# A change to a kernel

A Trainium2 kernel in raw Bass. Each change is traced through the code before it is run; then its result is given, and at the end why.

## The inputs

The reference program's inputs, by name, type and shape:

~~~text
x: float32 [16, 256, 256]
ctx_1024: float32 [16, 256, 256]
L0_xattn_igate_kernel: float32 [768, 8]
L0_xattn_igate_bias: float32 [8]
L0_xattn_fgate_kernel: float32 [768, 8]
L0_xattn_fgate_bias: float32 [8]
L0_xattn_outnorm_weight: float32 [8, 32]
L0_ffn_w12: float32 [8, 1024, 256]
L0_ffn_w3: float32 [8, 256, 512]
L0_ffn_gate_w: float32 [8, 256]
~~~

## The kernel

This version passes the check below. Parts that the changes do not touch are left out, as marked.

~~~python
from contextlib import ExitStack
import numpy as np
import concourse.bass as bass
from concourse import mybir
ALU = mybir.AluOpType
ACT = mybir.ActivationFunctionType
AX = mybir.AxisListType
F32 = mybir.dt.float32
F32R = mybir.dt.float32r
BF16 = mybir.dt.bfloat16
F16 = mybir.dt.float16
I32 = mybir.dt.int32
U32 = mybir.dt.uint32
P = 128
B, S, E = 16, 256, 256
NH, DH = 8, 32
NE, HID = 8, 512
TOPK = 2
NC = S // P
# ... lines 20 to 22 left out
DV = DH + 1
WIDE = 3
# ... lines 25 to 35 stand in the diff
NX = 4
KS = float(DH) ** -0.5
# ... lines 38 to 44 left out
LEAD = 4
# ... lines 46 to 49 left out
def wait(eng, sem, value):
    if isinstance(value, int) and value <= 0:
        return
    eng.wait_ge(sem, value)
class Steps:
    def __init__(self, eng, sem, base):
        self.eng, self.sem, self.base, self.n = eng, sem, base, 0
    def then(self, ins):
        ins.then_inc(self.sem, 1)
        self.n += 1
        self.eng.wait_ge(self.sem, self.base + self.n)
def build(nc, x, ctx, ctxv, ctxT, gkq, gkk, gkv, ibias, fbias, onw, w12T, w3T, gateT, ident, lgc, rmc, trib, iota, pairsT, listT, slots0, floors, out):
# ... lines 62 to 64 left out
    table = nc.dram_tensor("token_table", (ROWS, ROW), F32).ap()
# ... lines 66 to 73 left out
    with ExitStack() as stack:
# ... lines 75 to 80 left out
        bank = [weighs[:, 0, :], weighs[:, 1, :], dots[:, 0, :], dots[:, 1, :]]
# ... lines 82 to 85 left out
        tri = sb("tri", [P, 2, P], BF16)
# ... lines 87 to 91 left out
        index = sb("index", [P, TILES], U32)
# ... lines 93 to 95 left out
        onwb = sb("onwb", [P, NH, DH])
        X = [sb(f"x3_{i}", [P, NC, NH, DH]) for i in range(2)]
        TOT = [sb(f"tot{i}", [P, NC * NH, DV]) for i in range(2)]
        X2N = [sb(f"x2n{i}", [P, NC, E]) for i in range(2)]
        X2T = sb("x2t", [P, NC * NK, P])
        wabs, wden, least, mu, var, z, lnz, sc = (
# ... lines 102 to 107 left out
        SQ = sb("sq", [P, NC * NH, DH])
# ... lines 109 to 143 left out
        a.close()
        r = ExitStack()
# ... lines 146 to 169 stand in the diff
        def pad(name, w):
            sb(name, [P, w], on=f)
# ... lines 172 to 200 left out
        abs_ready, log_ready, g_ready, dcol_ready, cols_psum, cols_ready, fm_ready = sems(
# ... lines 202 to 207 left out
        in3, inv3, inx, x_out, row_out = two("in3"), two("inv3"), two("inx"), two("x_out"), two("row_out")
# ... lines 209 to 212 left out
        o0_taken, o1_taken, post_steps, cen_ready, sq_ready = sems(
            "o0_taken", "o1_taken", "post_steps", "cen_ready", "sq_ready")
        z_ready, z_log, nb_ready, sc_ready, mix_steps, x2_ready = sems(
            "z_ready", "z_log", "nb_ready", "sc_ready", "mix_steps", "x2_ready")
        late_steps, var3_log, rstd3, x2n_ready = sems("late_steps", "var3_log", "rstd3", "x2n_ready")
        x2t_psum, x2t_ready, score_psum, score_ready = sems(
            "x2t_psum", "x2t_ready", "score_psum", "score_ready")
        route_consts, slots_in, r_steps, r_diff, r_exp, r_ones, r_ranks, rank_taken = sems(
            "route_consts", "slots_in", "r_steps", "r_diff", "r_exp", "r_ones", "r_ranks", "rank_taken")
        slots_ready, pairs_ready, placed, row_ready, list_in, list_psum, tables, may_add = sems(
            "slots_ready", "pairs_ready", "placed", "row_ready", "list_in", "list_psum", "tables", "may_add")
        y_added, w3_in = two("y_added"), two("w3_in")
        xg_in = [sem(f"xg_in_{i}") for i in range(NX)]
        xt_psum, xh_ready, xl_ready, up_ready, sg_ready, hd_ready = sems(
            "xt_psum", "xh_ready", "xl_ready", "up_ready", "sg_ready", "hd_ready")
# ... lines 228 to 234 stand in the diff
            with eng.Fori(UNROLLED // NX, TILES // NX) as it:
                for x in range(NX):
                    step(it * NX + x, x)
            for x in range(NX):
                step(TILES // NX * NX + x, x)
        def has(b, back):
            return 0 <= b - back < B
# ... lines 242 to 256 left out
        def group(g):
            lo, hi = GROUPS[g]
            return NC * lo, NC * (hi - lo), TOPK * NC * lo
        def three_parts(eng, ops, src, rows_, counter, base_, lo, hi):
            for q in range(lo, hi):
                from_ = src[rows_, :] if q == 0 else rest[rows_, 0, q - 1, :]
# ... lines 263 to 270 left out
        def _(sp):
# ... lines 272 to 375 left out
            def load_w3(j, i):
                wait(sp, w3l_ready, j - 1)
                e = sp.value_load(etab[0:1, bass.ds(j, 1)], min_val=0, max_val=NE - 1)
                sp.dma_start(W3[i][:], w3T[:, bass.ds(e * (KH * E), KH * E)]).then_inc(w3_in[i], 16)
            def order(j, o):
                at = sp.value_load(clear[0:1, bass.ds(j, 1)], min_val=16, max_val=16 * TILES)
                sp.wait_ge(y_added[1 - o], at)
                sp.sem_inc(may_add, 1)
# ... lines 384 to 386 left out
            sp.wait_ge(tables, 1)
            load_w3(0, 0)
# ... lines 389 to 395 stand in the diff
                    sp.sem_inc(may_add, 1)
                elif j < 3:
                    sp.wait_ge(y_added[1 - j % 2], 16)
# ... lines 399 to 404 stand in the diff
                    order(it * 2 + o, o)
            for j in range((TILES - 2) // 2 * 2, TILES):
# ... lines 407 to 409 left out
            for i in range(2):
                sp.wait_ge(x_out[i], 16 * (B // 2))
                sp.wait_ge(row_out[i], 16 * (B // 2))
        @block.scalar
        def _(act):
# ... lines 415 to 485 left out
            def near(b):
                act.wait_ge(pv_group, NC * b + 1)
                wait(act, x2_ready, b - 1)
                nc.scalar.copy(TOT[b % 2][:, 0:NH, :].rearrange("p h d -> p (h d)"),
                               bank[4][:, 0:NH * DV]).then_inc(o0_taken, 1)
            def state(b, i):
                act.wait_ge(kv_psum, b + 1)
                wait(act, inter_ready, b - 1)
                for j in range(HG):
                    lo, hi = j * DH, (j + 1) * DH
                    kv = bank[6][lo:hi, 0:NG * HG * DV].rearrange("p (n j d) -> p n j d", n=NG, j=HG)
                    nc.scalar.mul(KVB[i][lo:hi, :, j, :], kv[:, :, j, :], KS).then_inc(kvb_ready, 1)
            def turned(b):
# ... lines 499 to 507 stand in the diff
            def head_scales(b):
                act.wait_ge(z_ready, b + 1)
# ... lines 510 to 512 left out
                nc.scalar.activation(sc[:], lnz[:], ACT.Exp, scale=-0.5).then_inc(sc_ready, 1)
            def normal_rows(b):
# ... lines 515 to 520 stand in the diff
                ins.then_inc(x2n_ready, 1)
            def store_rows(b):
                i = b % 2
                act.wait_ge(x2n_ready, b + 1)
                act.dma_start(out_t[b], X[i][:].rearrange("p c h d -> p c (h d)")).then_inc(x_out[i], 16)
                act.dma_start(table_t[b], X2N[i][:]).then_inc(row_out[i], 16)
# ... lines 527 to 547 left out
            def odds(g):
                nt = group(g)[1]
                act.wait_ge(r_diff, g + 1)
                nc.scalar.activation(ex[:, 0:nt], diff[:, 0:nt], ACT.Exp).then_inc(r_exp, 1)
            weights(0, 0)
            for b in range(B):
# ... lines 554 to 557 left out
                if has(b, 3):
                    turned(b - 3)
                weights(b, 1)
# ... lines 561 to 586 stand in the diff
                if b == B - 1:
# ... lines 588 to 590 left out
            def expert(j, x):
# ... lines 592 to 608 left out
                    nc.scalar.copy(W3H[i][:], W3[i][:]).then_inc(w3h_ready, 1)
# ... lines 610 to 618 stand in the diff
                    row_scales(B - 2)
# ... lines 620 to 630 left out
                if j == 7:
                    turned(B - 1)
                if j == 9:
# ... lines 634 to 639 stand in the diff
        @block.vector
        def _(dve):
# ... lines 642 to 648 left out
            v.tensor_tensor(gc[:], gk[:], gv[:], ALU.add).then_inc(gc_ready, 1)
# ... lines 650 to 669 left out
            def preactivation(part):
                rows_ = (AHEAD, REST)[part]
                st = Steps(dve, pair_dve, 1 + K2 * part)
# ... lines 673 to 684 left out
            def maxima(part):
                rows_ = (AHEAD, REST)[part]
                st = Steps(dve, pair_dve, 1 + K2 * part)
# ... lines 688 to 692 left out
            def columns(part, from_):
                lo, hi = ((0, LEAD * NH), (LEAD * NH, B * NH))[part]
# ... lines 695 to 712 left out
            routing = Steps(dve, r_steps, 0)
            J, DUMMY, E32 = listc[:, 0:1], listc[:, 1:2], listc[:, 2:2 + NE]
            def te(t, nt):
                return t[:, 0:nt * NE].rearrange("p (t e) -> p t e", e=NE)
            def experts(nt):
                return io[:].unsqueeze(1).broadcast_to([P, nt, NE])
            def largest(g, k):
                c0, nt, _ = group(g)
                src = te(s2, nt) if k else scores[:, c0:c0 + nt, :]
                best = (m1, m2)[k]
                onehot = te(oh[:, k * nt * NE:(k + 1) * nt * NE], nt)
                def over_e(t):
                    return t[:, 0:nt].unsqueeze(2).broadcast_to([P, nt, NE])
                if k == 0:
# ... lines 727 to 735 stand in the diff
                c0, nt, _ = group(g)
                W = nt * NE
                v.tensor_tensor(diff[:, 0:nt], m2[:, 0:nt], m1[:, 0:nt], ALU.subtract).then_inc(r_diff, 1)
                routing.then(v.tensor_tensor(abf[:, 0:W], oh[:, 0:W], oh[:, W:2 * W], ALU.add))
                routing.then(v.tensor_reduce(fresh[:], te(abf, nt).rearrange("p t e -> p e t"), AX.X, ALU.add))
                if g:
# ... lines 742 to 755 stand in the diff
                routing.then(v.tensor_reduce(slotf[:, 0:TOPK * nt],
                                             prod[:, 0:2 * W].rearrange("p (t e) -> p t e", e=NE), AX.X, ALU.add))
                v.tensor_copy(slot[:, k0:k0 + TOPK * nt], slotf[:, 0:TOPK * nt]).then_inc(slots_ready, 1)
            def chances(g):
                _, nt, k0 = group(g)
                dve.wait_ge(r_exp, g + 1)
                if g == 0:
                    dve.wait_ge(route_consts, 48)
                routing.then(v.tensor_scalar(den2[:, 0:nt], ex[:, 0:nt], 1.0, None, ALU.add))
# ... lines 765 to 789 stand in the diff
                routing.then(v.tensor_reduce(rowf[:], sel[:], AX.X, ALU.add))
# ... lines 791 to 802 stand in the diff
                routing.then(v.tensor_copy(crow[0:1, 0:m], from_[0:1, 2 * w:2 * w + m]))
                routing.then(v.tensor_scalar(etab[0:1, lo:hi], crow[0:1, 0:m], float(NE - 1), None, ALU.min))
                routing.then(v.tensor_tensor(turns[0:1, 1:m], crow[0:1, 1:m], crow[0:1, 0:m - 1], ALU.not_equal))
                v.scalar_tensor_tensor(clear[0:1, lo:hi], turns[0:1, 0:m], 16.0, floor16[0:1, lo:hi],
                                       ALU.mult, ALU.add).then_inc(tables, 1)
            K3 = 5
            def heads(t):
                return t[:].unsqueeze(2).broadcast_to([P, NC * NH, DH])
# ... lines 811 to 818 left out
            def far(b):
                tot_ = TOT[b % 2]
                st = Steps(dve, post_steps, K3 * b)
# ... lines 822 to 830 left out
            def centre(b):
                tot_ = TOT[b % 2]
                vals = tot_[:, :, 0:DH]
                st = Steps(dve, post_steps, K3 * b + 1)
                dve.wait_ge(o1_taken, b + 1)
# ... lines 836 to 843 left out
                dve.sem_inc(cen_ready, 1)
                st.then(v.scalar_tensor_tensor(least[:], wden[:], HEAD_EPS, wden[:], ALU.mult, ALU.mult))
# ... lines 846 to 855 stand in the diff
                v.scalar_tensor_tensor(nb3[:], mv3[:, :, 0], -1.0, rs3[:], ALU.mult, ALU.mult).then_inc(nb_ready, 1)
            def take_scores(b, from_):
                dve.wait_ge(score_psum, b + 1)
                v.tensor_copy(scores[:, b * NC:(b + 1) * NC, :], from_.rearrange("p (c e) -> p c e", c=NC)
                              ).then_inc(score_ready, 1)
            def free_low(s):
                n = 2 * s + 1
                dve.wait_ge(free_hi, 2 * s + 2)
                v.tensor_tensor(flat_l[:, (W1 + n) * HID:(W1 + n + 1) * HID], room(flat_l, W1 + n, HID),
                                room(flat_h, W1 + n, HID), ALU.subtract).then_inc(free_lo, 1)
            def last_low(b):
# ... lines 867 to 872 stand in the diff
                i = b % 2
                if has(b, 1):
                    far(b - 1)
# ... lines 876 to 897 stand in the diff
                if b == 0:
# ... lines 899 to 907 stand in the diff
                    take_scores(b - 3, SCORES)
# ... lines 909 to 914 stand in the diff
                dve.wait_ge(xh_ready, j + 1)
                wait(dve, up_ready, 2 * (j - 1))
                v.tensor_tensor(XL[i][:].rearrange("p k s -> p (k s)"), bank[4][:, 0:E],
                                XH[i][:].bitcast(F32).rearrange("p k s -> p (k s)"),
                                ALU.subtract).then_inc(xl_ready, 1)
            def expert(j, i):
# ... lines 921 to 932 left out
                if up:
# ... lines 934 to 936 left out
                    v.tensor_tensor(HD[i][:], SG[i][:], bank[2 * i + 1][:], ALU.mult).then_inc(hd_ready, 1)
                if ahead:
                    low(j + 1, o)
                if down:
                    dve.wait_ge(y_psum, j)
                    wait(dve, y_added[o], 8 * (j - 1 - o))
                    v.tensor_scalar(YS[o][:], bank[6][:, 0:E], prob[:, j - 1:j], None, ALU.mult).then_inc(ys_ready, 1)
                if up:
                    dve.wait_ge(w3h_ready, j + 1)
                    wait(dve, y_psum, j - 1)
                    v.tensor_tensor(W3L[i][:], W3[i][:], W3H[i][:].bitcast(F32),
                                    ALU.subtract).then_inc(w3l_ready, 1)
                remains(j)
# ... lines 950 to 987 stand in the diff
        def _(pool):
            q = nc.gpsimd
            def low(piece, src, count):
                pool.wait_ge(w_hi, count)
                at = bass.ds(piece * HID, HID)
                q.tensor_tensor(flat_l[:, at], src, flat_h[:, at].bitcast(F32), ALU.subtract).then_inc(w_lo, 1)
            def load_w(piece, i, count):
                wait(pool, w_lo, count)
                pool.sem_inc(pool_carrier, 1)
                q.dma_start(wst[i][:], w12T[:, bass.ds(piece * HID, HID)]).then_inc(wst_in[i], 16)
            def gate_rests(part):
                rows_ = (AHEAD, REST)[part]
                pool.wait_ge(g_there, part + 1)
                pool.sem_inc(g_rest, 1)
# ... lines 1002 to 1030 left out
            def weighted(b, i):
                pool.wait_ge(inv3[i], loaded(b, i, LOADSV))
                wait(pool, kv_psum, b - 1)
                q.tensor_tensor(VW[i][:], AUG[i][:, 0],
                                cols[:, 0, bass.ds(b * NH, NH)].unsqueeze(2).broadcast_to([P, NH, DV]),
                                ALU.mult).then_inc(vw_ready, 1)
            def mix(b):
                i = b % 2
                parts_ = [TOT[i][:, c * NH:(c + 1) * NH, 0:DH] for c in range(NC)]
                pool.wait_ge(sc_ready, b + 1)
                for c in range(NC):
                    q.tensor_tensor(parts_[c], parts_[c], sc[:, c * NH:(c + 1) * NH].unsqueeze(2)
                                    .broadcast_to([P, NH, DH]), ALU.mult).then_inc(mix_steps, 1)
                for c in range(NC):
                    pool.wait_ge(mix_steps, 2 * NC * b + c + 1)
                    if c == NC - 1:
                        pool.sem_inc(y_done, 1)
                    q.tensor_tensor(parts_[c], parts_[c], onwb[:], ALU.mult).then_inc(mix_steps, 1)
                pool.wait_ge(inx[i], 8 * (b - i) + 16)
                for c in range(NC):
                    pool.wait_ge(mix_steps, 2 * NC * b + NC + c + 1)
                    ins = q.tensor_tensor(X[i][:, c], X[i][:, c], parts_[c], ALU.add)
                ins.then_inc(x2_ready, 1)
            def place(g, lo, hi):
                k0 = group(g)[2]
                pool.wait_ge(slots_ready, g + 1)
                pool.wait_ge(pairs_ready, g + 1)
                for k in range(k0 + lo, k0 + hi):
# ... lines 1059 to 1067 stand in the diff
            weighted(0, 0)
            for b in range(B):
                if b == B - 1:
# ... lines 1071 to 1076 stand in the diff
                                accum_op=ALU.add).then_inc(added[1 - b % 2], 16)
                if FREE_AT < b <= FREE_AT + FREE_STEPS:
                    n = 2 * (b - 1 - FREE_AT)
                    pool.wait_ge(free_minus, b - FREE_AT)
                    q.dma_start(flat_l[:, (W1 + n) * HID:(W1 + n + 1) * HID], minus2[:],
# ... lines 1082 to 1143 stand in the diff
        def _(pe):
            mm = nc.tensor.matmul
# ... lines 1146 to 1206 left out
            def values(b, i, c):
# ... lines 1208 to 1213 left out
                for h in range(NH):
# ... lines 1215 to 1217 left out
                    from_ = (hg * 2 + j % 2) * P
# ... lines 1219 to 1221 left out
            def turn_rows(b):
                pe.wait_ge(x2n_ready, b + 1)
                pe.wait_ge(o1_taken, min(b + 3, B))
                wait(pe, x2t_ready, b)
                for n in range(NC * NK):
                    ins = nc.tensor.transpose(bank[7][:, n * P:(n + 1) * P],
                                              X2N[b % 2][:, n // NK, n % NK * P:(n % NK + 1) * P], id_f[:])
                ins.then_inc(x2t_psum, 1)
            def route(b, to, at):
                pe.wait_ge(x2t_ready, b + 1)
                wait(pe, score_ready, b)
# ... lines 1233 to 1237 left out
            def ranks(g, to):
                _, nt, _ = group(g)
                W = nt * NE
                pe.wait_ge(r_ones, g + 1)
                mm(to[:, 0:W], tri[:, 0, :], abf[:, 0:W], start=True, stop=False)
                if g:
                    mm(to[:, 0:W].rearrange("p (t e) -> p t e", e=NE), tri[:, 1, :],
# ... lines 1245 to 1253 stand in the diff
                    nc.tensor.transpose(to[:, c * w:(c + 1) * w], listed[0:w, :, c], id_f[0:w, 0:w])
                nc.tensor.transpose(to[0:1, 2 * w:3 * w], cnt[0:w, 0:1], id_f[0:w, 0:w]).then_inc(list_psum, 1)
# ... lines 1256 to 1258 left out
            for b in range(B):
# ... lines 1260 to 1262 left out
                wait(pe, score_ready, b - 3)
                wait(pe, kvb_ready, HG * b)
                for n in range(NG):
# ... lines 1266 to 1272 stand in the diff
                if has(b, 3):
                    turn_rows(b - 3)
                if b == 2:
                    pe.wait_ge(o1_taken, 2)
                    columns(1, bank[7])
                exponents(b, i, 1)
                values(b, i, 0)
# ... lines 1280 to 1285 stand in the diff
                wait(pe, x2t_ready, b - 2)
                wait(pe, o1_taken, b)
                for n in range(NG):
                    ins = mm(bank[7][:, n * HG * DV:(n + 1) * HG * DV], kept(flat_h, b)[:, n, P:S],
# ... lines 1290 to 1296 stand in the diff
                if b + 1 < B:
                    exponents(b + 1, o, 0)
                values(b, i, 1)
            def rows(j, x):
                pe.wait_ge(xg_in[x], (16 // NX) * (j - x) + 16)
# ... lines 1302 to 1305 left out
            def expert(j, x):
                i, o = x % 2, 1 - x % 2
                up, ahead, down = stages(j)
                def half_up(half):
                    acc = bank[2 * i + half][:]
                    for k in range(NK):
                        wh = w12h[:, bass.ds(e, 1), k, half * HID:(half + 1) * HID].rearrange("p a h -> p (a h)")
                        wl = w12l[:, bass.ds(e, 1), k, half * HID:(half + 1) * HID].rearrange("p a h -> p (a h)")
                        mm(acc, XH[i][:, k, :], wl, start=(k == 0), stop=False)
# ... lines 1315 to 1321 stand in the diff
                    pe.wait_ge(xl_ready, j + 1)
                    wait(pe, hd_ready, j - 1)
# ... lines 1324 to 1334 left out
                if ahead:
                    rows(j + 1, (x + 1) % NX)
                if down:
# ... lines 1338 to 1343 stand in the diff
                        mm(acc, HTH[o][:, k, :], W3H[o][:, k * E:(k + 1) * E], start=False, stop=False)
                    pe.wait_ge(htl_ready, j)
                    for k in range(KH):
                        ins = mm(acc, HTL[o][:, k, :], W3H[o][:, k * E:(k + 1) * E], start=False, stop=(k == KH - 1))
                    ins.then_inc(y_psum, 1)
# ... lines 1349 to 1360 stand in the diff
                    turn_rows(B - 2)
                if j == 5:
                    route(B - 2, bank[7], 0)
                if j == 7:
                    pe.wait_ge(score_ready, B - 1)
                    turn_rows(B - 1)
                if j == 8:
# ... lines 1368 to 1377 stand in the diff
            rows(0, 0)
            pe.wait_ge(w_lo, W1)
            for i in range(2):
                pe.wait_ge(added[i], ADDED[i])
# ... lines 1382 to 1387 stand in the diff
           L0_xattn_fgate_bias, L0_xattn_outnorm_weight, L0_ffn_w12, L0_ffn_w3, L0_ffn_gate_w):
# ... lines 1389 to 1444 left out
~~~

## The check

Each version is built for the chip and then run in the instruction-level simulator with its race detector on. The run must end, and the outputs must be finite and agree with the reference within bounds. A version can fail by a data race, a semaphore race, a deadlock, NaN or inf, wrong values, a read of memory that it has not written, or a refusal by the build. The simulator fills memory that was never written with NaN and refuses most reads of bytes that still belong to an earlier tile.

## Change 1, to the kernel above

~~~diff
--- before.py
+++ after.py
@@ -25,11 +25,13 @@
 N = B * S
 NT = N // P
 TILES = (N * TOPK + NE * (P - 1)) // P
-CUT = B // 2
-FIRST = (CUT * S * TOPK - NE * (P - 1) + P - 1) // P
-GROUPS = ((0, 3), (3, 6), (6, CUT), (CUT, 12), (12, B))
-MOST = NC * 4 * NE
-LISTS = ((0, FIRST, 32), (FIRST, TILES, 64))
+GROUPS = ((0, 3), (3, 7), (7, 12), (12, B))
+MOST = NC * 5 * NE
+CUTS = (7, 12, B)
+FULL = [-(-(c * S * TOPK - NE * (P - 1)) // P) for c in CUTS[:2]]
+LISTS = ((0, FULL[0]), (FULL[0], FULL[1]), (FULL[1], TILES))
+LANES = 32
+TOTALS = 96
 ROWS = N + 2 * P
 ROW = E
 KH = HID // P
@@ -146,24 +148,25 @@
         minus2 = sb("minus2", [P, HID], on=r)
         def rt(name, w, dt=F32):
             return sb(name, [P, w], dt, on=r)
-        m1, m2, first, diff, ex, den2 = (rt(n, NC * 4) for n in ("m1", "m2", "first", "diff", "ex", "den2"))
-        ta, tb, s2 = (rt(n, MOST) for n in ("ta", "tb", "s2"))
+        m1, m2, first, diff, ex, den2 = (rt(n, NC * 5) for n in ("m1", "m2", "first", "diff", "ex", "den2"))
+        ta, s2 = (rt(n, MOST) for n in ("ta", "s2"))
         oh, prod = rt("oh", TOPK * MOST), rt("prod", TOPK * MOST)
         abf = rt("abf", MOST, BF16)
         fresh = rt("fresh", NE)
         seen = [rt(f"seen{i}", NE, BF16) for i in range(2)]
-        slotf = rt("slotf", TOPK * NC * 4)
+        slotf = rt("slotf", TOPK * NC * 5)
         slot = rt("slot", TOPK * NT, U32)
         pairs = sb("pairs", [P, TOPK * NT, 2], on=r)
         listed = sb("listed", [P, P, 2], on=r)
         listc = rt("listc", NE + 2)
         nei, neb = rt("nei", NE, I32), rt("neb", NE, I32)
         nef, done, toff, still = (rt(n, NE) for n in ("nef", "done", "toff", "still"))
+        now = rt("now", NE)
         base, offs, dlt, sel, ge = rt("base", NE + 1), rt("offs", NE + 2), rt("dlt", NE + 1), rt("sel", NE + 1), rt("ge", NE)
         rowf, cnt = rt("rowf", 1), rt("cnt", 1)
-        rowid = rt("rowid", 2, U32)
+        rowid = rt("rowid", len(LISTS), U32)
         zer = rt("zer", NE)
-        crow, turns, floor16 = rt("crow", TILES), rt("turns", TILES), rt("floor16", TILES)
+        crow, turns, floor16 = rt("crow", LANES), rt("turns", LANES), rt("floor16", TILES)
         r.close()
         early.close()
         f = ExitStack()
@@ -228,7 +231,7 @@
         ht_psum, hth_ready, htl_ready, y_psum, ys_ready = sems(
             "ht_psum", "hth_ready", "htl_ready", "y_psum", "ys_ready")
         w3h_ready, w3l_ready = sems("w3h_ready", "w3l_ready")
-        UNROLLED = 28
+        UNROLLED = 36
         def expert_tiles(eng, step):
             for j in range(UNROLLED):
                 step(j, j % NX)
@@ -389,7 +392,7 @@
             load_w3(1, 1)
             load_rows(B - 1, 1)
             for j in range(UNROLLED):
-                if j + 2 == FIRST:
+                if j + 2 == FULL[0]:
                     sp.wait_ge(tables, 2)
                 load_w3(j + 2, j % 2)
                 if j == 0:
@@ -399,6 +402,7 @@
                     sp.sem_inc(may_add, 1)
                 else:
                     order(j, j % 2)
+            sp.wait_ge(tables, 3)
             with sp.Fori(UNROLLED // 2, (TILES - 2) // 2) as it:
                 for o in range(2):
                     load_w3(it * 2 + o + 2, o)
@@ -499,9 +503,10 @@
                 act.wait_ge(x2t_psum, b + 1)
                 wait(act, score_psum, b)
                 nc.scalar.copy(X2T[:].rearrange("p k s -> p (k s)"), bank[7][:]).then_inc(x2t_ready, 1)
-            def squares(b, to):
+            def squares(b):
                 act.wait_ge(cen_ready, b + 1)
-                nc.scalar.activation(to, TOT[b % 2][:, :, 0:DH], ACT.Square).then_inc(sq_ready, 1)
+                wait(act, z_ready, b)
+                nc.scalar.activation(SQ[:], TOT[b % 2][:, :, 0:DH], ACT.Square).then_inc(sq_ready, 1)
             def row_scales(b):
                 act.wait_ge(late_steps, 2 * NC * (b + 1))
                 power(rs3[:], lnv3[:], mv3[:, :, 1], 0, var3_log, b + 1, rstd3)
@@ -515,6 +520,7 @@
                 i = b % 2
                 act.wait_ge(nb_ready, b + 1)
                 wait(act, row_out[i], 8 * (b - i))
+                wait(act, x2t_psum, b - 1)
                 for c in range(NC):
                     ins = nc.scalar.activation(X2N[i][:, c, :], X[i][:, c].rearrange("p h d -> p (h d)"),
                                                ACT.Identity, bias=nb3[:, c:c + 1], scale=rs3[:, c:c + 1])
@@ -561,26 +567,23 @@
                 if b == 0:
                     forget(1)
                 if has(b, 1):
-                    wait(act, row_out[1 - i], 8 * (b - 2 + i))
-                    wait(act, x2t_psum, b - 2)
-                    squares(b - 1, X2N[1 - i][:].rearrange("p c (h d) -> p (c h) d", h=NH))
-                if has(b, 2):
-                    row_scales(b - 2)
-                for gr, (lo, hi) in enumerate(GROUPS[:-1]):
-                    if b == hi + 3:
-                        odds(gr)
+                    squares(b - 1)
                 if b + 1 < B:
                     weights(b + 1, 0)
                 if has(b, 1):
                     head_scales(b - 1)
                 if has(b, 2):
-                    normal_rows(b - 2)
+                    row_scales(b - 2)
+                for gr, (lo, hi) in enumerate(GROUPS[:-1]):
+                    if b == hi + 4:
+                        odds(gr)
                 if b == 1:
                     gate_parts(1, 0, 2)
                     decays(1)
                     gate_parts(1, 2, 3)
                 if has(b, 2):
                     piece_high(b - 2, piece_hi if b - 2 < B - SOLO else last_hi)
+                    normal_rows(b - 2)
                     store_rows(b - 2)
                     if b - 2 < B - SOLO:
                         piece_minus(b - 2)
@@ -610,9 +613,10 @@
                 if isinstance(j, int):
                     remains(j)
             def remains(j):
+                if j == 0:
+                    turned(B - 3)
                 if j == 1:
-                    turned(B - 3)
-                    squares(B - 1, SQ[:])
+                    squares(B - 1)
                 if j in (2, 5, 9):
                     nc.scalar.preload_act_table_set("natural_log_exp_and_others")
                 if j == 2:
@@ -634,6 +638,7 @@
                     odds(len(GROUPS) - 1)
             near(B - 1)
             piece_high(B - 1, last_hi)
+            odds(2)
             act.wait_ge(xt_psum, 1)
             nc.scalar.copy(XH[0][:].rearrange("p k s -> p (k s)"), bank[4][:, 0:E]).then_inc(xh_ready, 1)
             expert_tiles(act, expert)
@@ -727,9 +732,9 @@
                     dve.wait_ge(score_ready, GROUPS[g][1])
                 routing.then(v.tensor_reduce(best[:, 0:nt], src, AX.X, ALU.max))
                 routing.then(v.tensor_tensor(te(ta, nt), src, over_e(best), ALU.is_equal))
-                routing.then(v.scalar_tensor_tensor(te(tb, nt), te(ta, nt), float(-NE), experts(nt), ALU.mult, ALU.add))
-                routing.then(v.tensor_reduce(first[:, 0:nt], te(tb, nt), AX.X, ALU.min))
-                routing.then(v.tensor_tensor(onehot, te(tb, nt), over_e(first), ALU.is_equal))
+                routing.then(v.scalar_tensor_tensor(te(ta, nt), te(ta, nt), float(-NE), experts(nt), ALU.mult, ALU.add))
+                routing.then(v.tensor_reduce(first[:, 0:nt], te(ta, nt), AX.X, ALU.min))
+                routing.then(v.tensor_tensor(onehot, te(ta, nt), over_e(first), ALU.is_equal))
                 if k == 0:
                     routing.then(v.scalar_tensor_tensor(te(s2, nt), onehot, -3.0e38, src, ALU.mult, ALU.add))
             def chosen(g):
@@ -742,14 +747,19 @@
                     v.tensor_tensor(seen[g % 2][:], fresh[:], seen[1 - g % 2][:], ALU.add).then_inc(r_ones, 1)
                 else:
                     v.tensor_copy(seen[0][:], fresh[:]).then_inc(r_ones, 1)
-            def slots(g, from_):
+            def take_ranks(g, from_):
                 _, nt, k0 = group(g)
                 W = nt * NE
                 dve.wait_ge(r_ranks, g + 1)
+                if g:
+                    more = float(P - 1) if g == len(GROUPS) - 1 else 0.0
+                    routing.then(v.tensor_scalar(nei[:], from_[:, TOTALS:TOTALS + NE], more, None, ALU.add))
                 routing.then(v.scalar_tensor_tensor(te(ta, nt), experts(nt), float(N),
                                                     from_[:, 0:W].rearrange("p (t e) -> p t e", e=NE), ALU.mult, ALU.add))
-                if g not in (2, len(GROUPS) - 1):
-                    dve.sem_inc(rank_taken, 1)
+                dve.sem_inc(rank_taken, 1)
+            def slots(g):
+                _, nt, k0 = group(g)
+                W = nt * NE
                 routing.then(v.tensor_tensor(prod[:, 0:2 * W].rearrange("p (k w) -> p k w", k=TOPK),
                                              oh[:, 0:2 * W].rearrange("p (k w) -> p k w", k=TOPK),
                                              ta[:, 0:W].unsqueeze(1).broadcast_to([P, TOPK, W]), ALU.mult))
@@ -765,25 +775,20 @@
                 routing.then(v.reciprocal(pairs[:, k0:k0 + nt, 1], den2[:, 0:nt]))
                 v.tensor_tensor(pairs[:, k0 + nt:k0 + 2 * nt, 1], ex[:, 0:nt], pairs[:, k0:k0 + nt, 1],
                                 ALU.mult).then_inc(pairs_ready, 1)
-            def counts(ph, totals):
+            def counts(ph):
                 if ph == 0:
                     routing.then(v.memset(zer[:], 0.0))
+                    routing.then(v.memset(done[:], 0.0))
                     routing.then(v.memset(base[:, 0:1], 0.0))
                     routing.then(v.memset(offs[:, 0:1], 0.0))
                     routing.then(v.memset(turns[:], 1.0))
                     routing.then(v.tensor_copy(offs[:, NE + 1:NE + 2], DUMMY))
-                    routing.then(v.tensor_copy(nei[:], totals))
-                else:
-                    routing.then(v.tensor_scalar(nei[:], totals, float(P - 1), None, ALU.add))
-                dve.sem_inc(rank_taken, 1)
                 routing.then(v.tensor_scalar(neb[:], nei[:], 7, None, ALU.arith_shift_right))
                 routing.then(v.tensor_copy(nef[:], neb[:]))
-                if ph:
-                    routing.then(v.tensor_tensor(still[:], nef[:], done[:], ALU.subtract))
-                    routing.then(v.tensor_tensor(toff[:], E32, done[:], ALU.add))
-                n_, start = (still, toff[:]) if ph else (nef, E32)
-                routing.then(v.tensor_tensor_scan(base[:, 1:], n_[:], zer[:], 0.0, ALU.add, ALU.add))
-                routing.then(v.tensor_tensor(offs[:, 1:NE + 1], start, base[:, 0:NE], ALU.subtract))
+                routing.then(v.tensor_tensor(still[:], nef[:], done[:], ALU.subtract))
+                routing.then(v.tensor_tensor(toff[:], E32, done[:], ALU.add))
+                routing.then(v.tensor_tensor_scan(base[:, 1:], still[:], zer[:], 0.0, ALU.add, ALU.add))
+                routing.then(v.tensor_tensor(offs[:, 1:NE + 1], toff[:], base[:, 0:NE], ALU.subtract))
                 routing.then(v.tensor_tensor(dlt[:], offs[:, 1:], offs[:, 0:NE + 1], ALU.subtract))
             def list_rows(ph):
                 routing.then(v.scalar_tensor_tensor(sel[:], base[:], J, dlt[:], ALU.is_le, ALU.mult))
@@ -791,12 +796,14 @@
                 v.tensor_tensor(rowid[:, ph:ph + 1], rowf[:], J, ALU.add).then_inc(row_ready, 1)
                 routing.then(v.tensor_scalar(ge[:], base[:, 1:], J, None, ALU.is_le))
                 v.tensor_reduce(cnt[:], ge[:], AX.X, ALU.add).then_inc(row_ready, 1)
-                if ph == 0:
-                    routing.then(v.tensor_scalar(done[:], base[:, 0:NE], -1.0, float(FIRST), ALU.mult, ALU.add))
-                    routing.then(v.scalar_tensor_tensor(done[:], done[:], 0.0, nef[:], ALU.max, ALU.min))
+                if ph < len(LISTS) - 1:
+                    lo, hi = LISTS[ph]
+                    routing.then(v.tensor_scalar(now[:], base[:, 0:NE], -1.0, float(hi - lo), ALU.mult, ALU.add))
+                    routing.then(v.scalar_tensor_tensor(now[:], now[:], 0.0, still[:], ALU.max, ALU.min))
+                    routing.then(v.tensor_tensor(done[:], done[:], now[:], ALU.add))
             def take_list(ph, from_):
-                lo, hi, w = LISTS[ph]
-                m = hi - lo
+                lo, hi = LISTS[ph]
+                m, w = hi - lo, LANES
                 dve.wait_ge(list_psum, ph + 1)
                 routing.then(v.tensor_copy(index[:, lo:hi], from_[:, 0:m]))
                 routing.then(v.tensor_copy(prob[:, lo:hi], from_[:, w:w + m]))
@@ -846,10 +853,10 @@
             def row_statistics(b):
                 dve.wait_ge(x2_ready, b + 1)
                 statistics(late_steps, b, X[b % 2][:].rearrange("p c h d -> p c (h d)"), st3, mv3)
-            def variances(b, from_):
+            def variances(b):
                 st = Steps(dve, post_steps, K3 * b + 4)
                 dve.wait_ge(sq_ready, b + 1)
-                st.then(v.tensor_reduce(var[:], from_, AX.X, ALU.add))
+                st.then(v.tensor_reduce(var[:], SQ[:], AX.X, ALU.add))
                 v.scalar_tensor_tensor(z[:], var[:], 1.0 / DH, least[:], ALU.mult, ALU.add).then_inc(z_ready, 1)
             def row_means(b):
                 dve.wait_ge(rstd3, b + 1)
@@ -867,6 +874,16 @@
                 dve.wait_ge(last_hi, b - (B - SOLO) + 1)
                 v.tensor_tensor(kept(flat_l, b).bitcast(F32R), kept(flat_l, b), kept(flat_h, b),
                                 ALU.subtract).then_inc(last_lo, 1)
+            def mix(b):
+                tot_ = TOT[b % 2][:, :, 0:DH]
+                dve.wait_ge(sc_ready, b + 1)
+                routing.then(v.tensor_tensor(tot_, tot_, heads(sc), ALU.mult))
+                routing.then(v.tensor_tensor(tot_.rearrange("p (c h) d -> p c h d", c=NC),
+                                             tot_.rearrange("p (c h) d -> p c h d", c=NC),
+                                             onwb[:].unsqueeze(1).broadcast_to([P, NC, NH, DH]), ALU.mult))
+                dve.wait_ge(inx[b % 2], 16 * (B // 2))
+                rows_ = X[b % 2][:].rearrange("p c h d -> p (c h) d")
+                v.tensor_tensor(rows_, rows_, tot_, ALU.add).then_inc(x2_ready, 1)
             RANKS = bank[6][:, 384:512]
             SCORES = bank[6][:, NH * DV:NH * DV + NC * NE]
             for b in range(B):
@@ -876,22 +893,11 @@
                 combine(b, 0)
                 if b == 2:
                     columns(1, bank[7])
-                for gr, (lo, hi) in enumerate(GROUPS[:-1]):
-                    if b == hi + 3:
-                        largest(gr, 1)
-                        chosen(gr)
                 if has(b, 1):
                     centre(b - 1)
-                for gr, (lo, hi) in enumerate(GROUPS[:3]):
+                for gr, (lo, hi) in enumerate(GROUPS[:-1]):
                     if b == hi + 4:
-                        slots(gr, RANKS)
-                        chances(gr)
-                        if gr == 2:
-                            counts(0, RANKS[:, 64:64 + NE])
-                if b == GROUPS[2][1] + 5:
-                    list_rows(0)
-                if has(b, 2):
-                    row_statistics(b - 2)
+                        take_ranks(gr, RANKS)
                 combine(b, 1)
                 if b == B - 1:
                     take_list(0, RANKS)
@@ -899,9 +905,9 @@
                     preactivation(1)
                     maxima(1)
                 if has(b, 1):
-                    variances(b - 1, X2N[1 - i][:].rearrange("p c (h d) -> p (c h) d", h=NH))
+                    variances(b - 1)
                 if has(b, 2):
-                    row_means(b - 2)
+                    row_statistics(b - 2)
                 if b == 1:
                     three_parts(dve, v, negM, REST, m_parts, 2 * PARTS - 1, 0, PARTS)
                 if has(b, 3) and b < B - 1:
@@ -909,6 +915,20 @@
                 for gr, (lo, hi) in enumerate(GROUPS[:-1]):
                     if b == hi + 2:
                         largest(gr, 0)
+                    if b == hi + 3:
+                        largest(gr, 1)
+                        chosen(gr)
+                    if b == hi + 4 and b < B - 1:
+                        slots(gr)
+                if has(b, 2):
+                    row_means(b - 2)
+                for gr in range(2):
+                    if b == GROUPS[gr][1] + 4:
+                        chances(gr)
+                if b == GROUPS[1][1] + 5:
+                    counts(0)
+                if b == GROUPS[1][1] + 6:
+                    list_rows(0)
                 if FREE_AT < b <= FREE_AT + FREE_STEPS:
                     free_low(b - FREE_AT - 1)
             def low(j, i):
@@ -950,38 +970,48 @@
             FINAL = bank[7][:, 384:512]
             def remains(j):
                 if j == 0:
-                    slots(3, FINAL)
+                    slots(2)
+                    chances(2)
                     centre(B - 1)
                 if j == 1:
-                    chances(3)
+                    take_scores(B - 3, bank[7][:, 0:NC * NE])
                     row_statistics(B - 2)
                 if j == 2:
-                    take_scores(B - 3, bank[7][:, 0:NC * NE])
-                    variances(B - 1, SQ[:])
+                    variances(B - 1)
+                    counts(1)
+                if j == 3:
+                    mix(B - 1)
+                if j == 4:
+                    row_statistics(B - 1)
                 if j == 5:
                     take_scores(B - 2, bank[7][:, 0:NC * NE])
-                    row_statistics(B - 1)
+                    list_rows(1)
                 if j == 8:
                     take_scores(B - 1, bank[7][:, 0:NC * NE])
-                    largest(4, 0)
+                    largest(3, 0)
                 if j == 9:
-                    largest(4, 1)
-                    chosen(4)
+                    largest(3, 1)
+                    chosen(3)
                 if j == 10:
-                    slots(4, FINAL)
-                    chances(4)
+                    take_ranks(3, FINAL)
+                    slots(3)
                 if j == 11:
-                    counts(1, FINAL[:, 64:64 + NE])
-                if j == 12:
-                    list_rows(1)
+                    chances(3)
+                if j == 16:
+                    take_list(1, bank[7])
+                if j == 20:
+                    counts(2)
                 if j == 21:
-                    take_list(1, bank[7])
+                    list_rows(2)
+                if j == 33:
+                    take_list(2, bank[7])
             last_low(B - 3)
             last_low(B - 2)
             take_scores(B - 4, SCORES)
             last_low(B - 1)
+            low(0, 0)
             far(B - 1)
-            low(0, 0)
+            take_ranks(2, RANKS)
             for j in range(TILES + 1):
                 expert(j, j % 2)
         @block.gpsimd
@@ -1059,9 +1089,9 @@
                     q.indirect_dma_start(out=places, out_offset=bass.IndirectOffsetOnAxis(ap=slot[:, k:k + 1], axis=0),
                                          in_=pairs[:, k, :], in_offset=None).then_inc(placed, 16)
             def fetch_list(ph):
-                w = LISTS[ph][2]
+                w = LANES
                 pool.wait_ge(row_ready, 2 * ph + 2)
-                pool.wait_ge(placed, 16 * TOPK * NT // 2 * (ph + 1))
+                pool.wait_ge(placed, 16 * TOPK * NC * CUTS[ph])
                 q.indirect_dma_start(out=listed[0:w].rearrange("p s c -> p (s c)"), out_offset=None, in_=place_rows,
                                      in_offset=bass.IndirectOffsetOnAxis(ap=rowid[0:w, ph:ph + 1], axis=0)
                                      ).then_inc(list_in, 16)
@@ -1071,6 +1101,10 @@
                     fetch_list(0)
                 if has(b, 2):
                     mix(b - 2)
+                if has(b + 1, 0):
+                    if b == LEAD - 1:
+                        pool.wait_ge(cols_ready, 2)
+                    weighted(b + 1, 1 - b % 2)
                 if has(b, 3):
                     pool.wait_ge(minus_ready, b - 2)
                     q.dma_start(flat_l[:, (b - 3 + KEPT) * HID:(b - 2 + KEPT) * HID], minus[1 - b % 2][:],
@@ -1082,62 +1116,67 @@
                                 accum_op=ALU.add).then_inc(free_added, 16)
                 if b == 1:
                     gate_rests(1)
-                if b == LEAD - 1:
-                    pool.wait_ge(cols_ready, 2)
-                if has(b + 1, 0):
-                    weighted(b + 1, 1 - b % 2)
                 if b == 8:
                     pool.wait_ge(slots_in, 16)
                 if b in (8, 9, 10):
                     place(0, 4 * (b - 8), 4 * (b - 7))
-                if b in (11, 12):
-                    place(1, 6 * (b - 11), 6 * (b - 10))
-                if b == 13:
-                    place(2, 0, 5)
+                if b == 11:
+                    place(1, 0, 2)
+                if b in (12, 13):
+                    place(1, 5 * b - 58, 5 * b - 53)
                 if b == 14:
-                    place(2, 5, 8)
+                    place(1, 12, 16)
+            def seen_rows(j):
+                for cut, (lo, hi) in zip(CUTS[:2], LISTS):
+                    if j < hi:
+                        return cut * S
+                return ROWS
             def gather(j):
                 x = j % NX
                 wait(pool, xt_psum, j - NX + 1)
                 q.indirect_dma_start(out=XG[x][:], out_offset=None,
-                                     in_=table[0:CUT * S, :] if j < FIRST else table,
+                                     in_=table[0:seen_rows(j), :],
                                      in_offset=bass.IndirectOffsetOnAxis(ap=index[:, j:j + 1], axis=0)
                                      ).then_inc(xg_in[x], 16)
             def add(j):
                 o = j % 2
                 pool.wait_ge(ys_ready, j + 1)
                 pool.wait_ge(may_add, j + 1)
-                q.indirect_dma_start(out=out[0:CUT * S, :] if j < FIRST else out, out_offset=bass.IndirectOffsetOnAxis(ap=index[:, j:j + 1], axis=0),
+                q.indirect_dma_start(out=out[0:seen_rows(j), :], out_offset=bass.IndirectOffsetOnAxis(ap=index[:, j:j + 1], axis=0),
                                      in_=YS[o][:], in_offset=None, compute_op=ALU.add).then_inc(y_added[o], 16)
             pool.wait_ge(tables, 1)
-            for i in range(2):
-                pool.wait_ge(x_out[i], 8 * CUT)
-                pool.wait_ge(row_out[i], 8 * CUT)
             pool.wait_ge(zero_out, 64)
             pool.wait_ge(s_ready, 2 * NG * (B - 1))
+            for i in range(2):
+                pool.wait_ge(x_out[i], 16 * (CUTS[1] // 2))
+                pool.wait_ge(row_out[i], 16 * (CUTS[1] // 2))
             for j in range(NX - 1):
                 gather(j)
             mix(B - 2)
             for j in range(TILES + 1):
-                if j + NX - 1 == FIRST:
+                if j + NX - 1 == FULL[0]:
                     pool.wait_ge(tables, 2)
+                if j + NX - 1 == FULL[1]:
+                    pool.wait_ge(tables, 3)
                     for i in range(2):
                         pool.wait_ge(x_out[i], 16 * (B // 2))
                         pool.wait_ge(row_out[i], 16 * (B // 2))
                 if j + NX - 1 < TILES:
                     gather(j + NX - 1)
-                if j == 3:
-                    mix(B - 1)
                 if j >= 1:
                     add(j - 1)
-                if j in (1, 2):
-                    place(3, 2 * (j - 1), 2 * j)
-                if 4 <= j < 10:
-                    place(3, 2 * (j - 2), 2 * (j - 1))
-                if 11 <= j < 19:
-                    place(4, 2 * (j - 11), 2 * (j - 10))
-                if j == 19:
+                if j == 0:
+                    place(2, 0, 4)
+                if 1 <= j < 4:
+                    place(2, 2 * j + 2, 2 * j + 4)
+                if 4 <= j < 14:
+                    place(2, j + 6, j + 7)
+                if j == 14:
                     fetch_list(1)
+                if 15 <= j < 31:
+                    place(3, j - 15, j - 14)
+                if j == 31:
+                    fetch_list(2)
             for o in range(2):
                 pool.wait_ge(y_added[o], 16 * ((TILES + 1 - o) // 2))
         @block.tensor
@@ -1245,9 +1284,9 @@
                        seen[1 - g % 2][:].unsqueeze(1).broadcast_to([P, nt, NE]), start=False, stop=False)
                 for s in range(1, nt):
                     mm(to[:, s * NE:W], tri[:, 1, :], abf[:, 0:W - s * NE], start=False, stop=(s == nt - 1))
-                mm(to[:, 64:64 + NE], tri[:, 1, :], seen[g % 2][:], start=True, stop=True).then_inc(r_ranks, 1)
+                mm(to[:, TOTALS:TOTALS + NE], tri[:, 1, :], seen[g % 2][:], start=True, stop=True).then_inc(r_ranks, 1)
             def turn_list(ph, to):
-                w = LISTS[ph][2]
+                w = LANES
                 pe.wait_ge(list_in, 16 * (ph + 1))
                 pe.wait_ge(row_ready, 2 * ph + 2)
                 for c in range(2):
@@ -1266,7 +1305,7 @@
                     ins = mm(bank[6][:, n * HG * DV:(n + 1) * HG * DV], KN[i][:, n * P:(n + 1) * P],
                              VW[i][:, n * HG:(n + 1) * HG, :], start=True, stop=True)
                 ins.then_inc(kv_psum, 1)
-                for gr, (lo, hi) in enumerate(GROUPS[:3]):
+                for gr, (lo, hi) in enumerate(GROUPS[:-1]):
                     if b == hi + 4:
                         pe.wait_ge(kvb_ready, HG * (b + 1))
                         ranks(gr, bank[6][:, 384:512])
@@ -1280,6 +1319,7 @@
                 scores_(b, i, 1)
                 pe.wait_ge(kvb_ready, HG * (b + 1))
                 if b == B - 1:
+                    pe.wait_ge(rank_taken, 2)
                     turn_list(0, bank[6][:, 384:512])
                 if b == 2:
                     pe.wait_ge(cols_ready, 2)
@@ -1290,7 +1330,7 @@
                              KVB[i][:, n].rearrange("p j d -> p (j d)"), start=True, stop=True)
                 ins.then_inc(inter_ready, 1)
                 if has(b, 3) and b < B - 1:
-                    for gr, (lo, hi) in enumerate(GROUPS[:3]):
+                    for gr, (lo, hi) in enumerate(GROUPS[:-1]):
                         if b >= hi + 4:
                             wait(pe, rank_taken, gr + 1)
                     route(b - 3, bank[6], NH * DV)
@@ -1315,7 +1355,7 @@
                         mm(acc, XL[i][:, k, :], wh, start=False, stop=False)
                         ins = mm(acc, XH[i][:, k, :], wh, start=False, stop=(k == NK - 1))
                     ins.then_inc(up_ready, 1)
-                if isinstance(j, int) and j == FIRST:
+                if isinstance(j, int) and j == FULL[0]:
                     pe.wait_ge(tables, 2)
                 if up:
                     e = pe.value_load(etab[0:1, bass.ds(j, 1)], min_val=0, max_val=NE - 1)
@@ -1338,6 +1378,8 @@
                     acc = bank[6][:, 0:E]
                     pe.wait_ge(hth_ready, j)
                     pe.wait_ge(w3l_ready, j)
+                    if isinstance(j, int) and j == 1:
+                        pe.wait_ge(rank_taken, 3)
                     wait(pe, ys_ready, j - 1)
                     for k in range(KH):
                         mm(acc, HTH[o][:, k, :], W3L[o][:, k * E:(k + 1) * E], start=(k == 0), stop=False)
@@ -1349,12 +1391,8 @@
             FINAL = bank[7][:, 384:512]
             def remains(j):
                 if j == 0:
-                    pe.wait_ge(o1_taken, B)
-                    ranks(3, FINAL)
+                    turn_rows(B - 3)
                 if j == 1:
-                    pe.wait_ge(rank_taken, 4)
-                    turn_rows(B - 3)
-                if j == 2:
                     route(B - 3, bank[7], 0)
                 if j == 4:
                     pe.wait_ge(score_ready, B - 2)
@@ -1368,10 +1406,15 @@
                     route(B - 1, bank[7], 0)
                 if j == 10:
                     pe.wait_ge(score_ready, B)
-                    ranks(4, FINAL)
-                if j == 21:
-                    pe.wait_ge(rank_taken, 5)
+                    ranks(3, FINAL)
+                if j == 16:
+                    pe.wait_ge(rank_taken, 4)
                     turn_list(1, bank[7])
+                if j == 33:
+                    pe.wait_ge(tables, 2)
+                    turn_list(2, bank[7])
+                if j == UNROLLED - 1:
+                    pe.wait_ge(tables, 3)
             pe.wait_ge(tables, 1)
             route(B - 4, bank[6], NH * DV)
             pe.wait_ge(o0_taken, B)
@@ -1382,6 +1425,8 @@
             pe.wait_ge(free_added, 16 * FREE_STEPS)
             pe.wait_ge(free_lo, FREE_STEPS)
             pe.wait_ge(last_lo, SOLO)
+            pe.wait_ge(score_ready, B - 3)
+            ranks(2, bank[6][:, 384:512])
             expert_tiles(pe, expert)
 _OUT = (ROWS, E)
 def kernel(x, ctx_1024, L0_xattn_igate_kernel, L0_xattn_igate_bias, L0_xattn_fgate_kernel,
~~~

### Trace

1. Hunks in order.
- Constants: GROUPS of 3, 4, 5, 4 batches; CUTS 7/12/16; three LISTS; LANES 32; TOTALS 96.
- Routing tiles resized, `tb` dropped, `now` added, `crow`/`turns` cut to 32.
- UNROLLED 36. SP: `tables` waits 2 and 3.
- ACT: `squares` into SQ, `normal_rows` waits `x2t_psum`, `odds` at hi+4, `odds(2)` in the prologue.
- DVE: `slots` split into `take_ranks`/`slots`, `counts` generalised, `done` accumulated, `mix` added, loop and remains reordered.
- Pool: `weighted` earlier, places respread, `fetch_list` three times, `seen_rows`, mix(B-1) gone.
- PE: totals at column 96, `ranks(2)` in bank 6 after the loop, lists 1 and 2 in bank 7.

2. Numbers. TILES = 9208//128 = 71. FULL[0] = ceil(2568/128) = 21 and FULL[1] = ceil(5128/128) = 41, so the lists hold 21, 20 and 30 tiles, all under 32. After 7 batches at least 20.06 full tiles exist, hence 21; after 12, 41. The last list holds at most 71-41 = 30. `Fori(9, 17)` covers 36..67 and the tail 68..71, making TILES+1 = 72 steps. SP's `Fori(18, 34)` starts at 36 also. The counts agree.

3. Space. The largest group is 10 columns, MOST = 80. `ta`/`tb`/`s2` fall from 768 to 640 bytes, `oh`/`prod` grow by 256, `abf` by 32, the six small ones by 48, `slotf` by 16, `now` by 32, `rowid` by 4; `crow`/`turns` fall by 312. By plain byte sum the region shrinks slightly.

4. Do ranks and totals collide? W is at most 80, totals take 96..103 of a 128-column window ending at 512. The totals matmul has `start=True`, which clears the bank's written bits, as the Trainium skill's PSUM page says, but data stays and the rank group has already ended. No loss.

5. Groups in DVE order. g0: `largest` b=5, after take_scores(2) makes `score_ready` 3; `chosen` b=6; take_ranks, slots, chances b=7. g1: b=9, 10, 11. g2: b=14 (take_scores(11) gives 12), chosen b=15, take_ranks after the loop, slots at j=0. Can `ta` be overwritten between take_ranks and slots? At b=7 and b=11 no other group's `largest` runs; after the loop only `expert(0)` comes between. `oh` is rewritten only at b=9, 14 and j=8. Safe.

6. Bank 6. At b=7 and 11 PE's route waits `rank_taken` gr+1, so the next scores and KV matmuls follow the DVE read. At b=15 `rank_taken, 2` precedes `turn_list(0)`. `tables, 1` covers its reader, then route(B-4), then `score_ready, B - 3` = 13 before `ranks(2)`. The first down matmul at j=1 waits `rank_taken, 3`. No concurrent use.

7. Bank 7. turn_rows(B-3) waits `o1_taken` 16, set by far(B-1). Route(B-3) follows `x2t_ready` 14; turn_rows(B-2) waits `score_ready` 14. ranks(3) follows `score_ready` 16, turn_list(1) `rank_taken` 4, turn_list(2) `tables` 2. Each writer has its reader's signal.

8. Does the reordered loop cycle? ACT at b: squares(b-1), head_scales(b-1) on z_ready from DVE variances(b-1), row_scales(b-2) on DVE row_statistics(b-2), which needs Pool mix(b-2), which needs `sc_ready` from ACT b-1. Then DVE take_scores(b-3) needs PE and ACT turned(b-3), issued early in b. row_means needs rstd3, already ahead; odds precedes normal_rows, and chances follows row_means. No back edge. Pool's earlier `weighted(b+1)` needs `kv_psum` b, from PE iteration b-1.

9. SQ is one buffer. squares(b) waits `z_ready` b, and z follows the stepped reduction of SQ, so the earlier read is over. X2N: normal_rows waits the previous row_out and `x2t_psum` b-1, which is turn_rows(b-2), the last PE reader of that parity. nb3 and rs3: store_rows waits x2n_ready on ACT before the next row_scales.

10. After the loop. DVE low(0) needs XH; ACT needs near, piece_high, odds(2) on `r_diff` 3 (b=15) and `xt_psum` 1. PE rows(0) needs `o0_taken` and gather(0), whose printed waits do not include far(B-1). Moving low before far closes no printed cycle. Four lines inside `rows` are left out.

11. DVE mix(B-1) at j=3. `sc_ready` 16 comes from ACT head_scales(B-1), whose place in remains is left out; its z is ready at DVE j=2. `inx` 128 equals the former 8*14+16. Does its x2_ready increment race Pool's? DVE already waited for 15 in row_statistics(B-2) at j=1, so 16 is unambiguous. TOT is free after `sq_ready` 16. Operands are SBUF, [P,2,8,32] at most, three free dims. Pool's `y_done` reaches only 15 now; its waiters are left out. row_means(B-2) is also left out, so its place before the row_statistics(B-1) now at j=4 cannot be read.

12. Place counts. g0: 12 at b=8..10. g1: 2, then 2..7, 7..12, 12..16 = 16. g2: 4+6+10 = 20 by j=13. g3: 16 at j=15..30. fetch waits are 448, 768 and 1024 = 16 times 28, 48 and 64. Exact.

13. Lists in time. list_rows(1) at j=5, fetch at Pool j=14 (after add(13), gather(17)), turn and take at 16; Pool needs `tables` 2 at j=18, SP at 19, PE at 21. list_rows(2) at 21, fetch at 31, take at 33; PE waits 3 at 35, Pool at 38 before gather(41), SP after its unrolled loads, which reach 37 < 41. No engine before the take waits on the new list.

14. Counting. take_ranks(1) leaves nei for counts(0) at b=12; take_ranks(2) for counts(1) at j=2, before take_ranks(3) at j=10 adds 127. `now` is clipped to `still`, and `done` starts at zero. `base`, `cnt` and `dlt` are rewritten only after the take of the list before. `turns[0]` stays 1, a conservative wait.

15. Could x_out >= 96 be met by a later store? normal_rows(12) waits row_out[0] 96 before store 12; for x_out the reload of X must follow the earlier store, but that line is left out. The cut at 12 batches matches gathers of rows below 3072.

16. fetch_list(1) at Pool j=14 is followed at j=15..17 by scatters of group 3, before `tables` 2 is waited at j=18. Do they share bytes? Lanes 0..19 are tiles full after 12 batches; extra lanes are other full tiles or the dummy row. Group 3 ranks lie past each expert's first 12 batches. The bytes are disjoint, though whole-tensor ranges would overlap. The passing code likewise has several scatters to `places` in flight without waits, so whole-range treatment of such writes is unlikely, though not excluded for a read against a write.

17. Weighing: no certain fault was found. The riskiest new access is fetch_list(1) beside place(3), closed by full-tile or dummy rows only. Hidden placements of head_scales and row_means leave some doubt. The version is expected to pass, a data race being the likeliest alternative.

Verdict before the run: it passes the check (chance of passing: 69 in 100).

### Result

The version passed the check. It also gave the right result on a Trainium2 chip.

## Why change 1 passed

A near version deadlocked:

~~~text
DeadlockException: Deadlock detected!
simulate(): machine quiescent with 16 timeline(s) still parked — deadlock:
  Core 0: DVE waits for ACT, ACT waits for DVE.
  The program has branches, so an instruction said to be still to come may never run.
  Core 0: DVE is stuck at I-4253 (TensorScalarPtr, kernel.py:773): r_exp (Sem204) is 2 and must be >= 3. ACT I-2634 (Activation, kernel.py:557) would add 1, but comes 91 instructions after I-2498, where ACT is stuck.
[cut]
~~~

From that version to this one:

~~~diff
--- before.py
+++ after.py
@@ -639,4 +639,5 @@
             near(B - 1)
             piece_high(B - 1, last_hi)
+            odds(2)
             act.wait_ge(xt_psum, 1)
             nc.scalar.copy(XH[0][:].rearrange("p k s -> p (k s)"), bank[4][:, 0:E]).then_inc(xh_ready, 1)
~~~

The move of `odds` to `b == hi + 4` makes a pass easy to lose in the supply of `r_exp`. DVE `chances(g)` waits `dve.wait_ge(r_exp, g + 1)`, and only ACT `odds` adds to it. In ACT's loop `odds(gr)` runs at `b == hi + 4`. For `GROUPS` ending at 3, 7 and 12 that is b = 7, 11 and 16, and 16 is outside `range(B)`. The loop therefore supplies only 2.

DVE calls `chances(2)` at j = 0 and needs 3. The added `odds(2)`, placed before `expert_tiles`, gives the third. Its own wait, `r_diff` 3, is met by `chosen(2)` at DVE b = 15, so it closes no cycle.

The near version lacks exactly that line. Its message reports `r_exp` at 2 with 3 needed, and the next ACT increment 91 instructions beyond where ACT is stuck. That is likely `odds(len(GROUPS) - 1)` at j = 9. ACT's own wait is not named. It is likely on something DVE issues after `chances(2)`, for instance the `cen_ready` that `squares(B - 1)` needs from `centre(B - 1)`.

The deciding rule comes from the code and the message: an in-order engine's wait must be fed by an increment that the other engine can reach first. The version also gave the right result on the chip.

The trace in hindsight. The forecast was right, but no step closed the deciding risk. Step 10 lists "odds(2) on `r_diff` 3 (b=15)" only as something ACT needs. It never says that this call gives `r_exp` 3 to `chances(2)` at j = 0, and step 8 checks loop iterations only.

Step 5 is false in "`oh` is rewritten only at b=9, 14 and j=8". `largest(gr, 1)` also writes its second half at b = 6, 10 and 15 and at j = 9, and b = 5 writes the first half. The conclusion survives, since none falls between `chosen` and `slots` of a group.

Steps 10, 11 and 15 rest partly on left-out lines. Step 16 guesses how ranges are compared. The pass settles for the checker that neither the fetch beside `place(3)` nor the hidden placements fail.

To carry over. When a loop condition such as `b == hi + 4` no longer fires for the last looped group, count each semaphore's increments before each wait. Confirm that a call outside the loop supplies the missing one ahead of any wait on the consuming engine's later work.
